# A change to a kernel

A Trainium2 kernel in Tile. Each change is traced through the code before it is run; then its result is given, and at the end why.

## The inputs

The reference program's inputs, by name, type and shape:

~~~text
x: float32 [32, 128, 2048]
cond_128: float32 [32, 128]
fside_S_0: float32 [128]
L0_cond_W0: float32 [128, 128]
L0_cond_b0: float32 [128]
L0_cond_W1: float32 [128, 128]
L0_cond_b1: float32 [128]
L0_cond_W2: float32 [128, 8]
L0_cond_b2: float32 [8]
L0_cond_weight: float32 [8, 128, 128, 1]
L0_cond_bias_k: float32 [8, 128]
L0_ffn_W: float32 [2048, 2048]
L0_ffn_bias: float32 [2048]
L0_ffn_A: float32 [16, 16, 2048]
L0_ffn_Bf: float32 [16, 2048, 16]
L0_ffn_coeffs: float32 [16]
L0_ffn_scales: float32 [16]
L1_cond_weight: float32 [128, 32, 9]
L1_cond_c_weight: float32 [128, 128]
L1_ffn_up: float32 [16, 128, 512]
L1_ffn_down: float32 [16, 512, 128]
L1_ffn_perm: int32 [2048]
~~~

## The kernel

This version passes the check below.

~~~python
from contextlib import ExitStack
import concourse.bass as bass
import concourse.tile as tile
from concourse import mybir
from concourse.masks import make_identity
from concourse._compat import with_exitstack
FP = mybir.dt.float32
I32 = mybir.dt.int32
AF = mybir.ActivationFunctionType
ALU = mybir.AluOpType
AX = mybir.AxisListType
PSUM = bass.MemoryType.PSUM
DRAM = bass.MemoryType.DRAM
P = 128
B = 32
L = 2048
QW = 512
KEXP = 8
GR = 4
GC = 32
TAPS = 9
NPH = 4
NK = 4
NM = QW // NK
NQ = QW // 2
NCH = L // P
NH = 16
MC = 4
GB = 4
NG = B // GB
GT = GB * P
SLOTS = 24
SMALLS = (
    ("cond", B), ("W0", P), ("b0", 1), ("W1", P), ("b1", 1), ("W2", KEXP), ("b2", KEXP),
    ("bias_k", KEXP), ("cw", GR * P), ("fside", GR),
)
ROUNDS = ("P1", "P2", "P6", "P7", "P5", "P3", "P4")
THIRD = ("P2", "P6", "P7", "P5", "P3")
SKIP = ()
@with_exitstack
def adaln_ffn_kernel(
    ctx: ExitStack,
    tc: tile.TileContext,
    x: bass.AP,
    xT: bass.AP,
    smalls: bass.AP,
    mixT: bass.AP,
    WT: bass.AP,
    fbias: bass.AP,
    A: bass.AP,
    BfT: bass.AP,
    coeffs: bass.AP,
    toep: bass.AP,
    ffw: bass.AP,
    perm: bass.AP,
    out: bass.AP,
):
    nc = tc.nc
    dram = ctx.enter_context(tc.tile_pool(name="dram", bufs=1, space=DRAM))
    const = ctx.enter_context(tc.tile_pool(name="const", bufs=1))
    agp = ctx.enter_context(tc.tile_pool(name="agp", bufs=2))
    big = ctx.enter_context(tc.tile_pool(name="big", bufs=SLOTS))
    psum = ctx.enter_context(tc.tile_pool(name="psum", bufs=1, space=PSUM))
    banks = [psum.tile([P, QW], FP, name=f"bank{i}", tag=f"bank{i}") for i in range(8)]
    def slot(name, shape=(P, L)):
        return big.tile(list(shape), FP, name=name, tag="s")
    def bank():
        return banks.pop(0)
    def done(*ps):
        banks.extend(ps)
    def halves(t):
        return [t[:, r * NQ : (r + 1) * NQ] for r in range(2)]
    def scratch(name, shape=(P, L)):
        return dram.tile(list(shape), FP, name=name, tag=name)
    hx_d = [scratch(f"hx_d{g}", (L, 2, GT)) for g in range(NG)]
    wb_d = {
        (kh, oh, kc): scratch(f"wb_d{kh}{oh}{kc}")
        for kh in range(2) for oh in range(2) for kc in range(4)
    }
    t2_d = {kc: scratch(f"t2_d{kc}") for kc in range(4)}
    t3_d = {kc: scratch(f"t3_d{kc}") for kc in range(4)}
    w1_d = scratch("w1_d", (1, L))
    red_d = scratch("red_d", (P, L // GC))
    tw_d = scratch("tw_d")
    te_d = scratch("te_d", (P, KEXP * P))
    ag_d = [scratch(f"ag_d{i}") for i in range(B // NCH)]
    part_d = {
        (n, g): scratch(f"{n}_d{g}")
        for n in ("s1", "s2", "s3", "p1", "u1", "u2", "u3", "c00", "c01", "c10", "c11")
        for g in range(NG)
    }
    ident = const.tile([B, B], FP, name="ident", tag="ident")
    make_identity(nc, ident)
    mix = const.tile([P, KEXP, P], FP, name="mix", tag="mix")
    att_bc = const.tile([P, B * KEXP], FP, name="att_bc", tag="att_bc")
    aggb = const.tile([P, B], FP, name="aggb", tag="aggb")
    ctxb = const.tile([P, GR, B], FP, name="ctxb", tag="ctxb")
    ctx34 = const.tile([P, GR, B], FP, name="ctx34", tag="ctx34")
    pos = const.tile([P, NH], I32, name="pos", tag="pos")
    row = const.tile([P, NH], I32, name="row", tag="row")
    orow = const.tile([P, NG, NH], I32, name="orow", tag="orow")
    wsc = const.tile([P, 2], FP, name="wsc", tag="wsc")
    cs = const.tile([P, 4], FP, name="cs", tag="cs")
    a_sb = [slot(f"a_sb{h}", (P, 2, 2, 4, P)) for h in range(2)]
    bf_sb = [slot(f"bf_sb{h}", (P, 2, 2, QW)) for h in range(2)]
    def a_load(h, k0, k1):
        for ki in range(2):
            i0 = (2 * h + ki) * QW
            nc.sync.dma_start(
                a_sb[h][:, :, ki, k0:k1].rearrange("p c k i -> p c (k i)"),
                A[:, :, i0 + k0 * P : i0 + k1 * P],
            )
    def a_scale(h, k0, k1):
        for c in range(2):
            cols = a_sb[h][:, c, :, k0:k1]
            nc.vector.tensor_scalar(cols, cols, wsc[:, c : c + 1], None, ALU.mult)
    def b_load(h, q, o0=0, n=QW):
        i0 = (2 * h + q) * QW + o0
        nc.sync.dma_start(bf_sb[h][:, :, q, o0 : o0 + n], BfT[:, :, i0 : i0 + n])
    def warm_up():
        t = slot("warm", (P, QW))
        nc.vector.memset(t, 0.0)
        pw = bank()
        for _ in range(2):
            nc.tensor.matmul(pw, lhsT=t[:, 0:P], rhs=t, start=True, stop=True)
        done(pw)
    wsum = slot("wsum", (P, 2, 2, QW))
    def w_load(kh, oh, kc):
        t = slot(f"w_{kh}{oh}{kc}", (P, 2, 2, QW))
        nc.sync.dma_start(t.rearrange("p k o c -> p (k o c)"), WT[kh, oh, kc])
        return t
    def w_store(k, t):
        nc.gpsimd.dma_start(wb_d[k], t.rearrange("p k o c -> p (k o c)"))
    def w_make(k, t, between=lambda: None):
        kh, oh, kc = k
        for oi in range(2):
            for ki in range(2):
                pw = bank()
                n = QW // 2 if k == (0, 0, 0) and oi == 0 else QW
                for o0 in range(0, QW, n):
                    for c in range(2):
                        nc.tensor.matmul(
                            pw[:, o0 : o0 + n], lhsT=a_sb[kh][:, c, ki, kc],
                            rhs=bf_sb[oh][:, c, oi, o0 : o0 + n], start=(c == 0), stop=(c == 1),
                        )
                nc.vector.tensor_tensor(t[:, ki, oi], pw, t[:, ki, oi], ALU.add)
                done(pw)
                between()
        w_store(k, t)
    def a_combine(kh, tt):
        s = slot(f"sa_{kh}", (P, 4, 4, P))
        x11, x12, x21, x22 = (a_sb[kh][:, c, ki] for ki in range(2) for c in range(2))
        tt(s[:, 0], x21, x22, ALU.add)
        tt(s[:, 1], s[:, 0], x11, ALU.subtract)
        tt(s[:, 2], x11, x21, ALU.subtract)
        tt(s[:, 3], x12, s[:, 1], ALU.subtract)
        return {
            "P1": x11, "P2": x12, "P3": s[:, 3], "P4": x22,
            "P5": s[:, 0], "P6": s[:, 1], "P7": s[:, 2],
        }
    def b_combine(oh, tt):
        t = slot(f"tb_{oh}", (P, 4, QW))
        b11, b12, b21, b22 = (bf_sb[oh][:, c, oi] for c in range(2) for oi in range(2))
        parts = [
            (t[:, 0], b12, b11), (t[:, 1], b22, t[:, 0]), (t[:, 2], b22, b12), (t[:, 3], b21, t[:, 1])
        ]
        def part():
            if parts:
                tt(*parts.pop(0), ALU.subtract)
        return part, {
            "P1": b11, "P2": b21, "P3": b22, "P4": t[:, 3],
            "P5": t[:, 0], "P6": t[:, 1], "P7": t[:, 2],
        }
    def w_make_two(ks, ts, sa, tb):
        pxs, pys, pzs = ([bank() for _ in ks] for _ in range(3))
        def product(n, ps, first, last, ki, oi):
            for (_, _, kc), p, t in zip(ks, ps, ts):
                nc.tensor.matmul(
                    p, lhsT=sa[n][:, kc], rhs=tb[n], start=first, stop=last, skip_group_check=True
                )
                nc.vector.tensor_tensor(t[:, ki, oi], p, t[:, ki, oi], ALU.add)
        product("P1", pxs, True, False, 0, 0)
        product("P2", pzs, True, True, 0, 0)
        done(*pzs)
        product("P6", pxs, False, False, 0, 1)
        product("P5", pys, True, False, 1, 1)
        product("P7", pxs, False, False, 1, 1)
        product("P3", pys, False, True, 0, 1)
        done(*pys)
        product("P4", pxs, False, True, 1, 0)
        done(*pxs)
        for k, t in zip(ks, ts):
            w_store(k, t)
    def row_sums(oh, t):
        for ki in range(2):
            nc.vector.tensor_tensor(wsum[:, oh], wsum[:, oh], t[:, ki], ALU.add)
    def inner_weights(name, ts, between=lambda kc: None):
        t1, t2, t4 = (slot(f"{name}_t{k}", (P, 4, QW)) for k in (1, 2, 4))
        tt = nc.gpsimd.tensor_tensor
        for kc, t in enumerate(ts):
            between(kc)
            b11, b12, b21, b22 = (t[:, ki, oi] for ki in range(2) for oi in range(2))
            tt(t1[:, kc], b12, b11, ALU.subtract)
            tt(t2[:, kc], b22, t1[:, kc], ALU.subtract)
            tt(t4[:, kc], b21, t2[:, kc], ALU.subtract)
        for t in ts:
            tt(t[:, 0, 1], t[:, 1, 1], t[:, 0, 1], ALU.subtract)
        return {
            "t4": t4,
            "P1": [t[:, 0, 0] for t in ts], "P2": [t[:, 1, 0] for t in ts],
            "P3": [t[:, 1, 1] for t in ts], "P7": [t[:, 0, 1] for t in ts],
            "P4": [t4[:, kc] for kc in range(4)], "P5": [t1[:, kc] for kc in range(4)],
            "P6": [t2[:, kc] for kc in range(4)],
        }
    def x_load(g, tp, kh):
        t = slot(f"xt_{g}{tp}{kh}", (P, 2, 2, QW))
        nc.sync.dma_start(t.rearrange("p k s c -> p (k s c)"), xT[g, tp, kh])
        return t
    def part_load(n, g, shape=(P, 2, 2, QW)):
        t = slot(f"{n}_{g}", shape)
        nc.sync.dma_start(t.rearrange("p k s c -> p (k s c)"), part_d[n, g])
        return t
    def part_store(n, g, t, eng=nc.gpsimd):
        eng.dma_start(part_d[n, g], t.rearrange("p k s c -> p (k s c)"))
    def pieces(out, a, b, op):
        for i in range(2):
            for j in range(2):
                nc.gpsimd.tensor_tensor(out[:, i, j], a[:, i, j], b[:, i, j], op)
    def x_loads(r, g):
        return {
            "P1": lambda: [x_load(g, 0, 0)],
            "P2": lambda: [x_load(g, 0, 1)],
            "P6": lambda: [x_load(g, 1, 0), x_load(g, 1, 1), x_load(g, 0, 0)],
            "P7": lambda: [part_load("s3", g)] if g > 1 else [x_load(g, 0, 0), x_load(g, 1, 0)],
            "P5": lambda: [part_load("s1", g)],
            "P4": lambda: [x_load(g, 1, 1)],
            "P3": lambda: [x_load(g, 0, 1), part_load("s2", g)],
        }[r]()
    def x_combine(r, g, ts):
        a = ts[0]
        tt = nc.gpsimd.tensor_tensor
        if r == "P6":
            b, c, a = ts
            pieces(b, b, c, ALU.add)
            part_store("s1", g, b, nc.scalar)
            pieces(a, b, a, ALU.subtract)
            part_store("s2", g, a, nc.scalar)
        elif len(ts) > 1:
            pieces(a, a, ts[1], ALU.subtract)
        xa[steps.index((r, g))] = a
        s = slot(f"s_{r}{g}", (P, 4, QW))
        a11, a12, a21, a22 = a[:, 0, 0], a[:, 1, 0], a[:, 0, 1], a[:, 1, 1]
        tt(s[:, 0], a21, a22, ALU.add)
        tt(s[:, 1], s[:, 0], a11, ALU.subtract)
        tt(s[:, 2], a11, a21, ALU.subtract)
        tt(s[:, 3], a12, s[:, 1], ALU.subtract)
        return {
            "P1": a11, "P2": a12, "P3": s[:, 3], "P4": a22,
            "P5": s[:, 0], "P6": s[:, 1], "P7": s[:, 2],
        }
    xa = {}
    ADDED = {
        "P1": [(None, "p1")],
        "P2": [("p1", "c00")],
        "P6": [("p1", "u1")],
        "P7": [("u1", "u2")],
        "P5": [("u1", "u3"), ("u2", "c11")],
        "P4": [("u2", "c10")],
        "P3": [("u3", "c01")],
    }
    def multiply(r, g, lhs, rhs, olds, between):
        px, py, pz = bank(), bank(), bank()
        accs = olds if olds[0] is not None else [slot(f"m_{r}{g}", (P, 2, 2, QW))]
        fresh = set()
        def add(si, oi, ps):
            for acc in accs:
                to = acc[:, si, oi]
                if olds[0] is not None or (si, oi) in fresh:
                    nc.vector.tensor_tensor(to, ps, to, ALU.add)
                else:
                    nc.scalar.copy(to, ps)
            fresh.add((si, oi))
        def product(k, ps, first, last):
            for kc in range(4):
                nc.tensor.matmul(
                    ps, lhsT=lhs[k][:, bass.ts(kc, P)], rhs=rhs[k][kc],
                    start=first and kc == 0, stop=last and kc == 3, skip_group_check=True,
                )
        product("P1", px, True, False)
        add(0, 0, px)
        between(0)
        product("P2", pz, True, True)
        add(0, 0, pz)
        done(pz)
        between(1)
        product("P6", px, False, False)
        add(0, 1, px)
        between(2)
        product("P5", py, True, False)
        add(1, 1, py)
        between(3)
        product("P7", px, False, False)
        add(1, 1, px)
        between(4)
        product("P3", py, False, True)
        add(0, 1, py)
        done(py)
        between(5)
        product("P4", px, False, True)
        add(1, 0, px)
        done(px)
        for (_, new), acc in zip(ADDED[r], accs):
            part_store(new, g, acc, nc.sync)
    def third_weights(name, rhs):
        ops, quarters = [], []
        for i, k in enumerate(("P2", "P4")):
            t = slot(f"{name}_q{i}", (P, 4, 2, NQ))
            q = {"P1": [], "P2": [], "P3": [], "P4": [], "P5": [], "P6": [], "P7": []}
            for kc in range(2):
                (r11, r12), (r21, r22) = (halves(rhs[k][2 * h + kc]) for h in range(2))
                for n, r in zip(q, (r11, r21, r22, t[:, 3, kc], t[:, 0, kc], t[:, 1, kc], t[:, 2, kc])):
                    q[n].append(r)
                if i == 0:
                    tt = nc.gpsimd.tensor_tensor
                    tt(t[:, 0, kc], r12, r11, ALU.subtract)
                    tt(t[:, 1, kc], r22, t[:, 0, kc], ALU.subtract)
                    tt(t[:, 2, kc], r22, r12, ALU.subtract)
                    tt(t[:, 3, kc], r21, t[:, 1, kc], ALU.subtract)
            quarters.append(q)
        (r11, r12), (r21, r22) = (
            [rhs["t4"][:, 2 * h : 2 * h + 2, n * NQ : (n + 1) * NQ] for n in range(2)]
            for h in range(2)
        )
        ops = [
            (t[:, 0], r12, r11), (t[:, 1], r22, t[:, 0]), (t[:, 2], r22, r12), (t[:, 3], r21, t[:, 1])
        ]
        return quarters, ops
    def in_pair(r, g):
        return r in THIRD and (r, g // 2) not in SKIP
    def third_inputs(i, eng):
        (x11, x12), (x21, x22) = (
            [xa[n][:, 1, :, h * NQ : (h + 1) * NQ] for h in range(2)] for n in (i, i + 1)
        )
        tt = eng.tensor_tensor
        t = slot(f"sq_{i}", (P, 4, 2, NQ))
        tt(t[:, 0], x21, x22, ALU.add)
        tt(t[:, 1], t[:, 0], x11, ALU.subtract)
        tt(t[:, 2], x11, x21, ALU.subtract)
        tt(t[:, 3], x12, t[:, 1], ALU.subtract)
        return {
            "P1": x11, "P2": x12, "P3": t[:, 3], "P4": x22,
            "P5": t[:, 0], "P6": t[:, 1], "P7": t[:, 2],
        }
    def multiply_third(r, g, lhs, rhs, olds, between, quarters, sq):
        px, py = bank(), bank()
        if sq:
            qx, qy, qz = bank(), bank(), bank()
            both = [held.pop(), olds]
        def add(si, oi, ps):
            for acc in olds:
                nc.vector.tensor_tensor(acc[:, si, oi], ps, acc[:, si, oi], ALU.add)
        def product(k, ps, first, last):
            for kc in range(4):
                nc.tensor.matmul(
                    ps, lhsT=lhs[k][:, bass.ts(kc, P)], rhs=rhs[k][kc],
                    start=first and kc == 0, stop=last and kc == 3, skip_group_check=True,
                )
        def quarter(k, ps, first, last, *to):
            if not sq:
                return
            for i, out in enumerate(halves(ps)):
                for kc in range(2):
                    nc.tensor.matmul(
                        out, lhsT=sq[k][:, i, bass.ts(kc, P)], rhs=quarters[i][k][kc],
                        start=first and i == 0 and kc == 0, stop=last and i == 1 and kc == 1,
                        skip_group_check=True,
                    )
            for b, h in to:
                for acc in both[b]:
                    part = acc[:, :, 0, h * NQ : (h + 1) * NQ]
                    nc.vector.tensor_tensor(
                        part, ps.rearrange("p (s n) -> p s n", s=2), part, ALU.add
                    )
        product("P1", px, True, False)
        add(0, 0, px)
        between(0)
        quarter("P1", qx if sq else None, True, False, (0, 0))
        quarter("P2", qz if sq else None, True, True, (0, 0))
        if sq:
            done(qz)
        product("P5", py, True, False)
        add(1, 1, py)
        between(1)
        quarter("P6", qx if sq else None, False, False, (0, 1))
        quarter("P5", qy if sq else None, True, False, (1, 1))
        product("P6", px, False, False)
        add(0, 1, px)
        between(2)
        quarter("P7", qx if sq else None, False, False, (1, 1))
        quarter("P3", qy if sq else None, False, True, (0, 1))
        if sq:
            done(qy)
        product("P3", py, False, True)
        add(0, 1, py)
        done(py)
        between(3)
        quarter("P4", qx if sq else None, False, True, (1, 0))
        if sq:
            done(qx)
        product("P7", px, False, True)
        add(1, 1, px)
        add(1, 0, px)
        done(px)
        between(4)
        between(5)
        if not sq:
            held.append(olds)
            return
        for b, accs in enumerate(both):
            for (_, new), acc in zip(ADDED[r], accs):
                part_store(new, g - 1 + b, acc, nc.sync)
    held = []
    def outer_weights(r, kc):
        def get(d):
            t = slot(f"wo_{r}{kc}", (P, 2, 2, QW))
            nc.sync.dma_start(t.rearrange("p k o c -> p (k o c)"), d)
            return t
        def w(kh, oh):
            return wb_d[kh, oh, kc]
        srcs = {
            "P6": [w(1, 1), w(0, 1), w(0, 0)],
            "P7": [t3_d[kc]],
            "P5": [w(0, 1), w(0, 0)],
            "P4": [w(1, 0), t2_d[kc]],
            "P3": [w(1, 1)],
        }[r]
        ts = [get(d) for d in srcs]
        def combine():
            def keep(d, t):
                nc.scalar.dma_start(d[kc], t.rearrange("p k o c -> p (k o c)"))
            if len(ts) > 1:
                pieces(ts[0], ts[0], ts[1], ALU.subtract)
            if len(ts) > 2:
                keep(t3_d, ts[0])
                pieces(ts[2], ts[0], ts[2], ALU.add)
                keep(t2_d, ts[2])
            return ts[-1 if len(ts) > 2 else 0]
        return combine
    ags = {}
    late, ins, pms, xgs, x1ts, va, vb, hts, open_ = {}, {}, {}, {}, {}, {}, {}, {}, {}
    def mixed_kernel(b, ks):
        if ks[0] == 0:
            ags[b] = agp.tile([P, P], FP, name=f"ags_{b}", tag="ag")
        ag = ags[b]
        for k in ks:
            att = att_bc[:, b * KEXP + k : b * KEXP + k + 1]
            if k == 0:
                nc.vector.tensor_scalar(ag, mix[:, 0], att, None, ALU.mult)
            else:
                nc.vector.scalar_tensor_tensor(ag, mix[:, k], att, ag, ALU.mult, ALU.add)
        if ks[-1] == KEXP - 1:
            nc.scalar.dma_start(ag_d[b // NCH][:, bass.ts(b % NCH, P)], ags.pop(b))
    def mix_loads(b):
        g, tp, s = b // GB, b % GB // 2, b % 2
        ag = agp.tile([P, P], FP, name=f"agl_{b}", tag="ag")
        nc.sync.dma_start(ag, ag_d[b // NCH][:, bass.ts(b % NCH, P)])
        u = slot(f"u_{b}", (P, NPH, QW))
        for oh in range(2):
            nc.sync.dma_start(
                u[:, 2 * oh : 2 * oh + 2].rearrange("p o c -> p (o c)"),
                part_d[f"c{tp}{oh}", g][:, s * 1024 : (s + 1) * 1024],
            )
        xt = slot(f"x_{b}", (P, NPH, QW))
        nc.sync.dma_start(xt.rearrange("p f n -> p (f n)"), x[b])
        ins[b] = u, xt, ag
    def mix_bias(b):
        xt = ins[b][1]
        for f in range(NPH):
            nc.gpsimd.tensor_tensor(xt[:, f], xt[:, f], late["fb"][:, f], ALU.add)
    def mix_begin(b):
        pms[b] = [bank() for f in range(NPH)]
        for f, pm in enumerate(pms[b]):
            nc.scalar.mul(pm, late["w1"][:, f], aggb[:, b : b + 1])
    def mix_work(b):
        u, xt, ag = ins.pop(b)
        c, j = divmod(b, 2)
        if j == 0:
            xgs[c] = [slot(f"xg_{c}_{i}", (P, 2, 2, QW)) for i in range(2)]
        for f, pm in enumerate(pms.pop(b)):
            nc.tensor.matmul(
                pm, lhsT=ag, rhs=u[:, f], start=False, stop=True, skip_group_check=True
            )
            nc.vector.tensor_tensor(xt[:, f], pm, xt[:, f], ALU.add)
            done(pm)
            for i in range(2):
                nc.sync.dma_start(
                    xgs[c][i][f * GC : (f + 1) * GC, :, j], xt[i * 2 * GC : (i + 1) * 2 * GC, f]
                )
    def store(c, o, h, t):
        g, j = c // 2, c % 2
        nc.sync.dma_start(
            hx_d[g][:, o, j * 2 * P : (j + 1) * 2 * P].rearrange(
                "(p h s) t -> p h s t", h=2, s=2 * NM // GC
            )[:, h],
            t.rearrange("p k s j r c -> p (k s) (j r c)"),
        )
    def rows_tile(name):
        return slot(name, (P, 2, NM // GC, 2, GR, GC))
    def rows(t, k, i, v):
        for r in range(2):
            nc.vector.transpose(
                t[:, k, :, :, 2 * i + r].rearrange("p s j c -> p j s c"),
                v[:, r].rearrange("p j (s c) -> p j s c", c=GC),
            )
    def residual_rows(c, j, h):
        if j == 0:
            x1ts[c, h] = rows_tile(f"x1t_{c}{h}")
        t = x1ts[c, h]
        for k in range(2):
            for i in range(2):
                n0 = (2 * h + k) * NM
                nc.vector.transpose(
                    t[:, k, :, j, 2 * i : 2 * i + 2].rearrange("p s r c -> p r s c"),
                    xgs[c][i][:, :, j, n0 : n0 + NM].rearrange("p r (s c) -> p r s c", c=GC),
                )
        if j == 1:
            store(c, 1, h, x1ts.pop((c, h)))
    def conv_inputs(c, i, part):
        xg = xgs[c][i].rearrange("p r j n -> p (r j) n")
        d = [xg[:, :, k * NM : (k + 1) * NM] for k in range(NK)]
        tt, stt = nc.vector.tensor_tensor, nc.vector.scalar_tensor_tensor
        low, high = xg[:, :, 0 : 2 * NM], xg[:, :, 2 * NM : 4 * NM]
        if i == 0 and part == 0:
            vb[c] = slot(f"vb_{c}", (P, 2, 2, 4 * NM))
        if part < 2:
            if part == 0:
                va[c, i] = slot(f"va_{c}{i}", (P, 4, 4 * NM))
            v = [va[c, i][:, q].rearrange("p (r m) -> p r m", r=4) for q in range(4)]
            oes = [
                vb[c][:, h].rearrange("p q (r m) -> p (q r m)", r=4).rearrange(
                    "p (r k m) -> p r (k m)", r=4, k=2
                )
                for h in (1 - i, i)
            ]
            (o0, e0), (o1, e1) = ((t[:, :, 0:NM], t[:, :, NM : 2 * NM]) for t in oes)
            if part == 0:
                stt(oes[0], low, -4.0, high, ALU.mult, ALU.add)
                tt(v[0], e0, o0, ALU.add)
                tt(oes[1], high, low, ALU.subtract)
                stt(v[2], o1, 2.0, e1, ALU.mult, ALU.add)
            else:
                tt(v[1], e0, o0, ALU.subtract)
                stt(v[3], o1, -2.0, e1, ALU.mult, ALU.add)
        else:
            v0, v5 = (vb[c][:, i, q].rearrange("p (r m) -> p r m", r=4) for q in range(2))
            stt(v0, d[1], -5.0, d[3], ALU.mult, ALU.add)
            stt(v5, d[2], -1.25, d[0], ALU.mult, ALU.add)
            w0, w5 = v0[:, :, 1:NM], v5[:, :, 0 : NM - 1]
            stt(w0, d[3][:, :, 0 : NM - 1], 4.0, w0, ALU.mult, ALU.add)
            stt(w5, d[0][:, :, 1:NM], 0.25, w5, ALU.mult, ALU.add)
    def conv_product(ps, k, i, v, first, last):
        for r, (out, rhs) in enumerate(zip(halves(ps), halves(v))):
            w = late["tw"][:, k - 1] if 1 <= k <= 4 else late["te"][:, k // 5]
            nc.tensor.matmul(
                out, lhsT=w[:, 2 * i + r], rhs=rhs,
                start=first and r == 0, stop=last and r == 1, skip_group_check=True,
            )
    def biased(out, ps, c, i, bias, scale):
        for r in range(2):
            for j in range(2):
                part = slice((2 * r + j) * NM, (2 * r + j + 1) * NM)
                b = 2 * c + j
                nc.scalar.activation(
                    out[:, part], ps[:, part], AF.Identity,
                    bias=bias[:, 2 * i + r, b : b + 1], scale=scale,
                )
    def conv_tile(c, i, name):
        return agp.tile([P, QW], FP, name=f"{name}_{c}{i}", tag=name, bufs=1)
    def conv_begin(c, i):
        px, py = bank(), bank()
        v = va[c, i]
        conv_product(px, 1, i, v[:, 0], True, False)
        conv_product(py, 3, i, v[:, 2], True, False)
        q, s = conv_tile(c, i, "cq"), conv_tile(c, i, "cs")
        biased(q, px, c, i, ctxb, 2.0)
        nc.scalar.mul(s, py, 2.0)
        open_[c, i] = px, py, q, s
    def conv_middle(c, i):
        px, py, q, s = open_[c, i]
        v = va[c, i]
        conv_product(px, 2, i, v[:, 1], False, False)
        conv_product(py, 4, i, v[:, 3], False, True)
        r = conv_tile(c, i, "cr")
        biased(r, py, c, i, ctxb, 2.0)
        nc.vector.tensor_tensor(q, q, px, ALU.subtract)
        nc.vector.tensor_tensor(s, s, py, ALU.subtract)
        nc.vector.tensor_tensor(v[:, 2], px, r, ALU.add)
        done(py)
        open_[c, i] = px, q, s, r
    def conv_end(c, i):
        px, q, s, r = open_.pop((c, i))
        y = va[c, i]
        pd = bank()
        conv_product(pd, 5, i, vb[c][:, i, 1], True, True)
        conv_product(px, 0, i, vb[c][:, i, 0], False, True)
        stt = nc.vector.scalar_tensor_tensor
        nc.vector.tensor_tensor(y[:, 1], q, s, ALU.add)
        stt(q, s, 4.0, q, ALU.mult, ALU.add)
        nc.vector.tensor_tensor(y[:, 3], pd, q, ALU.add)
        biased(y[:, 0], px, c, i, ctx34, 1.0)
        done(pd, px)
        stt(y[:, 0], r, 0.25, y[:, 0], ALU.mult, ALU.add)
    def conv_rows(c, i):
        if i == 0:
            hts[c] = [rows_tile(f"ht_{c}{h}") for h in range(2)]
        y = va.pop((c, i))
        for k in (1, 2, 3, 0):
            rows(hts[c][k // 2], k % 2, i, y[:, k].rearrange("p (r j m) -> p r j m", r=2, j=2))
        if i == 1:
            for h, t in enumerate(hts.pop(c)):
                store(c, 0, h, t)
    def stage(k, f):
        for c in range(B // 2):
            n = k - (8 * c - 21)
            if -2 <= n <= 9:
                f(c, n)
    def stage_first(c, n):
        if n in (-2, 1):
            mix_loads(2 * c + (n == 1))
        if n in (-1, 2):
            mix_bias(2 * c + (n == 2))
    def stage_second(c, n):
        if n in (6, 9):
            conv_middle(c, int(n == 9))
        if n in (5, 8):
            conv_inputs(c, int(n == 8), 1)
        if n in (0, 2):
            mix_begin(2 * c + n // 2)
    def stage_third(k):
        stage(k, third_products)
        stage(k, third_rest)
    def third_products(c, n):
        if n in (5, 8):
            conv_begin(c, int(n == 8))
        if n in (6, 9):
            conv_end(c, int(n == 9))
        if n in (0, 2):
            mix_work(2 * c + n // 2)
    def third_rest(c, n):
        if n in (6, 9):
            conv_rows(c, int(n == 9))
        if n == 3:
            residual_rows(c, 0, 0)
            residual_rows(c, 0, 1)
        if n in (4, 5, 7, 8):
            conv_inputs(c, int(n > 5), 2 * (n in (5, 8)))
        if n in (4, 5):
            residual_rows(c, 1, n - 4)
        if n == 8:
            xgs.pop(c)
    ws = []
    t_ring, gl_ring = [], []
    def rings():
        for i in range(3):
            t = slot(f"t_{i}", (P, 2, 2, GT))
            t_ring.extend(t[:, j] for j in range(2))
        for i in range(2):
            t = slot(f"gl_{i}", (P, MC, GT))
            gl_ring.extend(t[:, m] for m in range(MC))
    def gather(g, h, t):
        nc.gpsimd.indirect_dma_start(
            out=t.rearrange("p k t -> p (k t)"), out_offset=None,
            in_=hx_d[g].rearrange("l k t -> l (k t)"),
            in_offset=bass.IndirectOffsetOnAxis(ap=row[:, h : h + 1], axis=0),
        )
    def gather_two(k):
        for i in range(2):
            ts[k + i] = t_ring.pop(0)
            gather(*heads[k + i], ts[k + i])
    def ffn_up(g, h, t):
        gl = [gl_ring.pop(0) for m in range(MC)]
        w = ws[h // 2][:, h % 2]
        for m in range(MC):
            pu = bank()
            nc.tensor.matmul(
                pu, lhsT=w[:, m * P : (m + 1) * P], rhs=t[:, 0], start=True, stop=True
            )
            nc.scalar.activation(gl[m], pu, AF.Gelu)
            done(pu)
        return gl
    def ffn_down(g, h, gl, t):
        pd = bank()
        w = ws[h // 2][:, h % 2]
        for m in range(MC):
            nc.tensor.matmul(
                pd, lhsT=w[:, (MC + m) * P : (MC + m + 1) * P], rhs=gl[m],
                start=(m == 0), stop=(m == MC - 1),
            )
        gl_ring.extend(gl)
        nc.vector.tensor_tensor(t[:, 1], pd, t[:, 1], ALU.add)
        done(pd)
        nc.gpsimd.indirect_dma_start(
            out=out, out_offset=bass.IndirectOffsetOnAxis(ap=orow[:, g, h : h + 1], axis=0),
            in_=t[:, 1], in_offset=None,
        )
        t_ring.append(t)
    def pair(k):
        t = slot(f"ws{k}", (P, 2, 8 * P))
        nc.sync.dma_start(t.rearrange("p h w -> p (h w)"), ffw[k])
        ws.append(t)
    def late_loads():
        late["tw"] = slot("tw_l", (P, 4, GR, P))
        nc.sync.dma_start(late["tw"].rearrange("p k r c -> p (k r c)"), tw_d)
        late["w1"] = slot("w1", (P, NPH, QW))
        nc.sync.dma_start(late["w1"].rearrange("p f n -> p (f n)"), w1_d.to_broadcast([P, L]))
        late["fb"] = slot("fb", (P, NPH, QW))
        nc.sync.dma_start(
            late["fb"].rearrange("p f n -> p (f n)"), fbias.to_broadcast([P, L])
        )
    def small():
        sm = slot("small")
        used = [0]
        def take(rows, cols):
            used[0] += cols
            return sm[0:rows, used[0] - cols : used[0]]
        cond_s, w0, b0s, w1, b1s, w2, b2s, bk, cw, fb = (take(P, n) for _, n in SMALLS)
        nc.scalar.dma_start(sm[:, 0 : used[0]], smalls)
        nc.scalar.dma_start(pos, perm)
        nc.scalar.dma_start(mix, mixT)
        h0, h1 = take(P, B), take(P, B)
        lg, ex, att = (take(B, KEXP) for _ in range(3))
        mx, su, rs = (take(B, 1) for _ in range(3))
        adiag = take(B, B * KEXP)
        ones = take(P, P)
        nc.gpsimd.memset(ones, 1.0)
        yield
        p0 = bank()
        nc.tensor.matmul(p0[:, :B], lhsT=w0, rhs=cond_s, start=True, stop=True)
        nc.scalar.activation(h0, p0[:, :B], AF.Gelu, bias=b0s)
        done(p0)
        yield
        p1 = bank()
        nc.tensor.matmul(p1[:, :B], lhsT=w1, rhs=h0, start=True, stop=True)
        nc.scalar.activation(h1, p1[:, :B], AF.Gelu, bias=b1s)
        done(p1)
        yield
        p2 = bank()
        nc.tensor.matmul(p2[:B, :KEXP], lhsT=h1, rhs=w2, start=True, stop=True)
        nc.vector.tensor_tensor(lg, p2[:B, :KEXP], b2s[0:B], ALU.add)
        done(p2)
        nc.vector.tensor_reduce(mx, lg, AX.X, ALU.max)
        nc.vector.tensor_scalar(lg, lg, mx, None, ALU.subtract)
        nc.scalar.activation(ex, lg, AF.Exp)
        nc.vector.tensor_reduce(su, ex, AX.X, ALU.add)
        nc.vector.reciprocal(rs, su)
        nc.vector.tensor_scalar(att, ex, rs, None, ALU.mult)
        nc.vector.tensor_tensor(
            adiag.rearrange("b (c k) -> b c k", k=KEXP),
            ident.unsqueeze(2).to_broadcast([B, B, KEXP]),
            att.unsqueeze(1).to_broadcast([B, B, KEXP]),
            ALU.mult,
        )
        yield
        p3 = bank()
        nc.tensor.matmul(p3[:, : B * KEXP], lhsT=ones[0:B], rhs=adiag, start=True, stop=True)
        nc.vector.tensor_copy(att_bc, p3[:, : B * KEXP])
        done(p3)
        ab = att_bc.rearrange("p (b k) -> p b k", k=KEXP)
        nc.vector.tensor_scalar(aggb, ab[:, :, 0], bk[:, 0:1], None, ALU.mult)
        for k in range(1, KEXP):
            nc.vector.scalar_tensor_tensor(
                aggb, ab[:, :, k], bk[:, k : k + 1], aggb, ALU.mult, ALU.add
            )
        for r in range(GR):
            p4 = bank()
            nc.tensor.matmul(
                p4[:, :B], lhsT=cw[:, r * P : (r + 1) * P], rhs=cond_s, start=True, stop=True
            )
            nc.vector.tensor_scalar(ctxb[:, r], p4[:, :B], fb[:, r : r + 1], None, ALU.add)
            done(p4)
        nc.vector.tensor_scalar(ctx34, ctxb, 0.75, None, ALU.mult)
        nc.vector.tensor_scalar(row, pos, 3, 9, ALU.bitwise_and, ALU.logical_shift_left)
        nc.vector.tensor_scalar(
            orow[:, 0], pos, 0x1FC, None, ALU.bitwise_and
        )
        nc.vector.tensor_scalar(orow[:, 1], pos, 9, None, ALU.logical_shift_right)
        nc.vector.tensor_tensor(row, row, orow[:, 0], ALU.add)
        nc.vector.tensor_tensor(row, row, orow[:, 1], ALU.add)
        for g in range(NG):
            nc.vector.tensor_scalar(orow[:, g], pos, g * L, None, ALU.add)
        yield
        while len(made) < 16:
            yield
        wsq = slot("wsq", (P, NPH, 16, GC))
        red, four = take(P, 4 * 16), take(GC, 4 * 4 * 16)
        col, line = take(GC, 4 * 16), take(GC, 4 * 16)
        for o in range(NPH):
            nc.vector.transpose(wsq[:, o].rearrange("p j c -> p (j c)"), wsum[:, o // 2, o % 2])
            nc.vector.tensor_reduce(red[:, o * 16 : (o + 1) * 16], wsq[:, o], AX.X, ALU.add)
        yield
        nc.scalar.dma_start(red_d, red)
        yield
        nc.scalar.dma_start(
            four.rearrange("c (g j) -> c g j", g=4), red_d.rearrange("(g c) j -> c g j", g=4)
        )
        yield
        nc.vector.tensor_reduce(col, four.rearrange("c (g j) -> c j g", g=4), AX.X, ALU.add)
        nc.vector.transpose(line, col)
        yield
        nc.scalar.dma_start(
            w1_d.rearrange("u (h j c) -> (u j) h c", h=2, c=GC),
            line.rearrange("j (h c) -> j h c", c=GC),
        )
        yield
        tw, t1 = slot("tw", (P, 4, GR, P)), slot("t1", (P, 4, GR, P))
        nc.sync.dma_start(t1[:, 0:3], toep)
        yield
        yield
        T0, T1, T2 = (t1[:, i] for i in range(3))
        stt = nc.vector.scalar_tensor_tensor
        nc.vector.tensor_tensor(tw[:, 1], T0, T2, ALU.add)
        nc.scalar.mul(tw[:, 1], tw[:, 1], -1 / 6)
        yield
        stt(tw[:, 0], T1, -1 / 6, tw[:, 1], ALU.mult, ALU.add)
        stt(tw[:, 1], T1, 1 / 6, tw[:, 1], ALU.mult, ALU.add)
        yield
        stt(tw[:, 3], T2, 4.0, T0, ALU.mult, ALU.add)
        nc.scalar.mul(tw[:, 3], tw[:, 3], 1 / 12)
        yield
        stt(tw[:, 2], T1, 1 / 6, tw[:, 3], ALU.mult, ALU.add)
        stt(tw[:, 3], T1, -1 / 6, tw[:, 3], ALU.mult, ALU.add)
        nc.sync.dma_start(tw_d, tw.rearrange("p k r c -> p (k r c)"))
        yield
        nc.scalar.mul(T0, T0, 0.25)
        nc.scalar.mul(T1, T2, 4.0)
        nc.sync.dma_start(te_d, t1[:, 0:2].rearrange("p k r c -> p (k r c)"))
        yield
    ctx.enter_context(tc.manual_schedule())
    made = []
    blocks = [
        (kh, oh, kc) for kh, oh in ((0, 0), (0, 1), (1, 1), (1, 0)) for kc in range(4)
    ]
    steps = [(r, g) for r in ROUNDS for g in range(NG)]
    warm_up()
    nc.sync.dma_start(cs, coeffs)
    nc.vector.tensor_tensor(wsc, cs[:, 0:2], cs[:, 2:4], ALU.mult)
    a_load(0, 0, 1)
    a_scale(0, 0, 1)
    b_load(0, 0, 0, QW // 2)
    b_load(0, 0, QW // 2, QW // 2)
    b_load(0, 1)
    a_load(0, 1, 4)
    a_scale(0, 1, 4)
    wt = {k: w_load(*k) for k in blocks[0:2]}
    xs = {0: [x_load(0, 0, 0)]}
    for k in blocks[2:4]:
        wt[k] = w_load(*k)
    for q in range(2):
        b_load(1, q)
    for k in blocks[4:6]:
        wt[k] = w_load(*k)
    nc.gpsimd.memset(wsum, 0.0)
    lhs, sa, tb = {}, {}, {}
    sa[0] = a_combine(0, nc.gpsimd.tensor_tensor)
    first = [wt.pop(k) for k in blocks[0:4]]
    part, tb[1] = b_combine(1, nc.vector.tensor_tensor)
    def make_first(kc):
        t = first[kc]
        if kc == 3:
            w_make(blocks[kc], t, part)
        else:
            w_make(blocks[kc], t)
        made.append(blocks[kc])
        if kc == 2:
            lhs[0] = x_combine(*steps[0], xs.pop(0))
        nc.gpsimd.tensor_tensor(wsum[:, 0, 1], wsum[:, 0, 1], t[:, 0, 1], ALU.add)
    rhs = inner_weights("P1", first, make_first)
    a_load(1, 0, 4)
    unsummed, unsummed_first = [], list(first)
    olds = {}
    chain = small()
    nxt, waiting, ts = {}, {}, {}
    heads = [(g, h) for g in range(NG) for h in range(NH)]
    def olds_load(i):
        r, g = steps[i]
        olds[i] = [old and part_load(old, g) for old, _ in ADDED[r]]
    for i, (r, g) in enumerate(steps):
        ri = i // NG
        last_round = ri + 1 == len(ROUNDS)
        if i + 1 < len(steps):
            if i + 1 not in xs:
                xs[i + 1] = x_loads(*steps[i + 1])
            if not last_round:
                lhs[i + 1] = x_combine(*steps[i + 1], xs.pop(i + 1))
                if r in THIRD and g == 0:
                    quarters, quarter_ops = third_weights(r, rhs)
                if in_pair(r, g) and g % 2 == 0 and g > 0 and r != "P6":
                    sq = third_inputs(i, nc.gpsimd)
        if i == 0:
            olds_load(0)
        if i + 1 < len(steps) and not last_round:
            olds_load(i + 1)
        ahead = i + 2 < len(steps) and ri > 0 and not last_round
        if ahead and steps[i + 2][0] != "P6":
            xs[i + 2] = x_loads(*steps[i + 2])
        if g == NG - (1 if ri else 2) and ri < len(ROUNDS) - 1:
            nxt = inner_weights(ROUNDS[ri + 1], [nxt[kc] for kc in range(4)])
        if ri == 0:
            ks = blocks[4 + 2 * g : 6 + 2 * g]
            if ks:
                two = [wt.pop(k) for k in ks]
                w_make_two(ks, two, sa[ks[0][0]], tb[ks[0][1]])
                made.extend(ks)
                if g == 1:
                    a_scale(1, 0, 4)
                    sa[1] = a_combine(1, nc.gpsimd.tensor_tensor)
                if g == 3:
                    part, tb[0] = b_combine(0, nc.gpsimd.tensor_tensor)
                    for _ in range(4):
                        part()
                for k, t in zip(ks, two):
                    unsummed.append((k[1], t))
                    if k[:2] == (1, 0):
                        nxt[k[2]] = t
        elif ri + 1 < len(ROUNDS):
            for k, combine in waiting.items():
                nxt[k] = combine()
            waiting = {}
            if 2 <= g < 6:
                waiting[g - 2] = outer_weights(ROUNDS[ri + 1], g - 2)
        if last_round and g == 0:
            late_loads()
        if last_round and g == 2:
            late["te"] = mix.rearrange("p (k r) c -> p k r c", k=2)
            nc.sync.dma_start(mix.rearrange("p k c -> p (k c)"), te_d)
        k0 = 3 * (g - NG)
        if last_round:
            stage(k0, stage_first)
        def between(j):
            b = (ri - 1) * (NG - 2) + g + 1 if ri > 0 else g - (NG - 2)
            if (g in range(1, NG - 1) if ri > 0 else g >= NG - 2) and b < B and j < KEXP // 2:
                mixed_kernel(b, (2 * j, 2 * j + 1))
            if ri == 0 and j == 2:
                for k in blocks[6 + 2 * g : 8 + 2 * g]:
                    wt[k] = w_load(*k)
            if r in THIRD and j < 4 and quarter_ops:
                nc.vector.tensor_tensor(*quarter_ops.pop(0), ALU.subtract)
            if j == 3 and ahead and steps[i + 2][0] == "P6":
                xs[i + 2] = x_loads(*steps[i + 2])
            if ri == 0 and j in (1, 3) and unsummed:
                row_sums(*unsummed.pop())
            if ri == 0 and j == 5 and unsummed_first:
                t = unsummed_first.pop(0)
                tt = nc.vector.tensor_tensor
                tt(wsum[:, 0, 0], wsum[:, 0, 0], t[:, 0, 0], ALU.add)
                tt(wsum[:, 0], wsum[:, 0], t[:, 1], ALU.add)
            if last_round:
                if j == 3 and i + 1 < len(steps):
                    lhs[i + 1] = x_combine(*steps[i + 1], xs.pop(i + 1))
                    olds_load(i + 1)
                if j in (2, 4):
                    stage(k0 + j // 2, stage_first)
                if j % 2:
                    stage_third(k0 + j // 2)
                else:
                    stage(k0 + j // 2, stage_second)
        if ri == 0 and g > 1:
            other = x_load(g, 1, 0)
        if in_pair(r, g):
            multiply_third(
                r, g, lhs.pop(i), rhs, olds.pop(i), between, quarters, sq if g % 2 else None
            )
        else:
            multiply(r, g, lhs.pop(i), rhs, olds.pop(i), between)
        if ri == 0 and g > 1:
            pieces(other, xa[i], other, ALU.subtract)
            part_store("s3", g, other)
        xa.pop(i - 1, None)
        if in_pair(r, g) and g % 2 == 0 and (g == 0 or r == "P6"):
            sq = third_inputs(i, nc.vector)
        next(chain, None)
        if i > 5:
            next(chain, None)
        if last_round and g >= 6:
            pair(g - 6)
        if last_round and g == 7:
            rings()
            gather_two(0)
        if g == NG - 1 and ri + 1 < len(ROUNDS):
            rhs = nxt
            nxt = {}
    before = None
    for k, (g, h) in enumerate(heads):
        if k % 2 == 0 and k + 2 < len(heads):
            gather_two(k + 2)
        stage(k, stage_first)
        if k % 2 == 0 and k // 2 + 2 < NH // 2:
            pair(k // 2 + 2)
        t = ts.pop(k)
        gl = ffn_up(g, h, t)
        stage(k, stage_second)
        if before is not None:
            ffn_down(*before)
        stage_third(k)
        before = (g, h, gl, t)
    ffn_down(*before)
def kernel(**inputs):
    import numpy as np
    import concourse.bacc as bacc
    from concourse.bass_utils import run_bass_kernel_spmd
    a = {k: np.asarray(v) for k, v in inputs.items()}
    order = np.arange(L).reshape(NM, NK, NPH).transpose(2, 1, 0).ravel()
    chan = np.arange(P).reshape(2, 2, GC).transpose(0, 2, 1).ravel()
    cw = a["L1_cond_weight"].reshape(GR, GC, GC, TAPS)
    toep = np.zeros((NPH, GC, 3, GR, NPH, GC), cw.dtype)
    for i in range(NPH):
        for j in range(NPH):
            for s in range(3):
                k = NPH * (s - 1) + i - j + TAPS // 2
                if 0 <= k < TAPS:
                    toep[i, :, s, :, j, :] = cw[:, :, :, k].transpose(2, 0, 1)
    WT = a["L0_ffn_W"].T[:, order].reshape(2, 2, 4, P, 2, 2, QW)
    xT = a["x"].reshape(NG, 2, 2, P, 2, 2, 4, P)
    down = a["L1_ffn_down"].reshape(NH, MC, P, P).transpose(0, 2, 1, 3).reshape(NH, P, MC * P)
    ffw = np.concatenate([a["L1_ffn_up"], down], axis=2)
    cw1 = a["L1_cond_c_weight"].T.reshape(P, GR, 1, GC)
    smalls = {
        "cond": a["cond_128"].T,
        "W0": a["L0_cond_W0"],
        "b0": a["L0_cond_b0"],
        "W1": a["L0_cond_W1"],
        "b1": a["L0_cond_b1"],
        "W2": a["L0_cond_W2"],
        "b2": np.tile(a["L0_cond_b2"], (P, 1)),
        "bias_k": a["L0_cond_bias_k"].T[chan],
        "cw": np.tile(cw1, (1, 1, NPH, 1)),
        "fside": np.tile(a["fside_S_0"].reshape(GR, GC).T, (NPH, 1)),
    }
    laid = {
        "x": a["x"][:, chan][:, :, order],
        "xT": xT.transpose(0, 1, 4, 7, 5, 2, 6, 3).reshape(NG, 2, 2, P, L),
        "smalls": np.concatenate([smalls[n].reshape(P, w) for n, w in SMALLS], axis=1),
        "mixT": a["L0_cond_weight"][..., 0].transpose(2, 0, 1)[:, :, chan],
        "WT": WT.transpose(0, 4, 2, 3, 1, 5, 6).reshape(2, 2, 4, P, L),
        "fbias": a["L0_ffn_bias"].reshape(1, L)[:, order],
        "A": a["L0_ffn_A"].reshape(2, P, L).transpose(1, 0, 2),
        "BfT": a["L0_ffn_Bf"].transpose(0, 2, 1).reshape(2, P, L).transpose(1, 0, 2)[:, :, order],
        "coeffs": np.concatenate(
            [np.repeat(a[f"L0_ffn_{n}"], 16).reshape(2, P).T for n in ("coeffs", "scales")], axis=1
        ),
        "toep": toep.reshape(P, 3, GR, P),
        "ffw": ffw.reshape(NH // 2, 2, P, 8 * P).transpose(0, 2, 1, 3).reshape(NH // 2, P, L),
        "perm": a["L1_ffn_perm"].reshape(NH, P).T,
    }
    nc = bacc.Bacc("TRN2", target_bir_lowering=False, num_devices=1)
    arrays, args = {}, []
    for name, v in laid.items():
        v = np.ascontiguousarray(v)
        arrays[f"in_{name}"] = v
        args.append(
            nc.dram_tensor(f"in_{name}", v.shape, mybir.dt.from_np(v.dtype), kind="ExternalInput").ap()
        )
    args.append(nc.dram_tensor("out_0", (NG * L, GT), FP, kind="ExternalOutput").ap())
    with tile.TileContext(nc) as tc:
        adaln_ffn_kernel(tc, *args)
    r = run_bass_kernel_spmd(nc, [arrays], core_ids=[0])
    o = r.results[0]["out_0"].reshape(NG, L, GB, P)
    return np.ascontiguousarray(o.transpose(0, 2, 3, 1)).reshape(B, P, L)
~~~

## The check

Each version is built for the chip and then run in the instruction-level simulator with its race detector on. The run must end, and the outputs must be finite and agree with the reference within bounds. A version can fail by a data race, a semaphore race, a deadlock, NaN or inf, wrong values, a read of memory that it has not written, or a refusal by the build. The simulator fills memory that was never written with NaN and refuses most reads of bytes that still belong to an earlier tile. Tile gives a tile its slot at its first write; tiles of one tag take their slots in the order in which the code first writes them, while other ready work may be reordered; a deadlock over slots is found when the kernel is built.

## Change 1, to the kernel above

~~~diff
--- before.py
+++ after.py
@@ -86,7 +86,7 @@
     ag_d = [scratch(f"ag_d{i}") for i in range(B // NCH)]
     part_d = {
         (n, g): scratch(f"{n}_d{g}")
-        for n in ("s1", "s2", "s3", "p1", "u1", "u2", "u3", "c00", "c01", "c10", "c11")
+        for n in ("s1", "s2", "s3", "c00", "c01", "c10", "c11")
         for g in range(NG)
     }
     ident = const.tile([B, B], FP, name="ident", tag="ident")
@@ -259,27 +259,39 @@
             "P5": s[:, 0], "P6": s[:, 1], "P7": s[:, 2],
         }
     xa = {}
-    ADDED = {
-        "P1": [(None, "p1")],
-        "P2": [("p1", "c00")],
-        "P6": [("p1", "u1")],
-        "P7": [("u1", "u2")],
-        "P5": [("u1", "u3"), ("u2", "c11")],
-        "P4": [("u2", "c10")],
-        "P3": [("u3", "c01")],
+    SUMS = {
+        "P1": (None, ("c00", "c01"), None),
+        "P2": (None, ("c00",), ALU.add),
+        "P6": (None, ("c01",), ALU.add),
+        "P7": ("c01", ("c11", "c10"), None),
+        "P5": (None, ("c01", "c11"), ALU.add),
+        "P3": (None, ("c01",), ALU.add),
+        "P4": (None, ("c10",), ALU.add),
     }
-    def multiply(r, g, lhs, rhs, olds, between):
+    def sum_store(r, g, acc):
+        for n in SUMS[r][1]:
+            if SUMS[r][2]:
+                nc.gpsimd.dma_start(
+                    part_d[n, g], acc.rearrange("p k s c -> p (k s c)"), accum_op=SUMS[r][2]
+                )
+            else:
+                part_store(n, g, acc, nc.sync)
+    def put(acc, fresh, si, oi, ps):
+        to = acc[:, si, oi]
+        if (si, oi) in fresh:
+            nc.vector.tensor_tensor(to, ps, to, ALU.add)
+        else:
+            nc.scalar.copy(to, ps)
+            fresh.update([(si, oi), (si, oi, 0), (si, oi, 1)])
+    def begin(r, g, old):
+        if old is not None:
+            return old, {(si, oi, *h) for si in range(2) for oi in range(2) for h in ((), (0,), (1,))}
+        return slot(f"m_{r}{g}", (P, 2, 2, QW)), set()
+    def multiply(r, g, lhs, rhs, old, between):
         px, py, pz = bank(), bank(), bank()
-        accs = olds if olds[0] is not None else [slot(f"m_{r}{g}", (P, 2, 2, QW))]
-        fresh = set()
+        acc, fresh = begin(r, g, old)
         def add(si, oi, ps):
-            for acc in accs:
-                to = acc[:, si, oi]
-                if olds[0] is not None or (si, oi) in fresh:
-                    nc.vector.tensor_tensor(to, ps, to, ALU.add)
-                else:
-                    nc.scalar.copy(to, ps)
-            fresh.add((si, oi))
+            put(acc, fresh, si, oi, ps)
         def product(k, ps, first, last):
             for kc in range(4):
                 nc.tensor.matmul(
@@ -309,8 +321,7 @@
         product("P4", px, False, True)
         add(1, 0, px)
         done(px)
-        for (_, new), acc in zip(ADDED[r], accs):
-            part_store(new, g, acc, nc.sync)
+        stores.append((r, g, acc))
     def third_weights(name, rhs):
         ops, quarters = [], []
         for i, k in enumerate(("P2", "P4")):
@@ -351,14 +362,14 @@
             "P1": x11, "P2": x12, "P3": t[:, 3], "P4": x22,
             "P5": t[:, 0], "P6": t[:, 1], "P7": t[:, 2],
         }
-    def multiply_third(r, g, lhs, rhs, olds, between, quarters, sq):
+    def multiply_third(r, g, lhs, rhs, old, between, quarters, sq):
         px, py = bank(), bank()
+        acc, fresh = begin(r, g, old)
         if sq:
             qx, qy, qz = bank(), bank(), bank()
-            both = [held.pop(), olds]
+            both = [held.pop(), (acc, fresh)]
         def add(si, oi, ps):
-            for acc in olds:
-                nc.vector.tensor_tensor(acc[:, si, oi], ps, acc[:, si, oi], ALU.add)
+            put(acc, fresh, si, oi, ps)
         def product(k, ps, first, last):
             for kc in range(4):
                 nc.tensor.matmul(
@@ -376,11 +387,22 @@
                         skip_group_check=True,
                     )
             for b, h in to:
-                for acc in both[b]:
-                    part = acc[:, :, 0, h * NQ : (h + 1) * NQ]
+                acc, fresh = both[b]
+                part = acc[:, :, 0, h * NQ : (h + 1) * NQ]
+                new = [si for si in range(2) if (si, 0, h) not in fresh]
+                if not new:
                     nc.vector.tensor_tensor(
                         part, ps.rearrange("p (s n) -> p s n", s=2), part, ALU.add
                     )
+                    continue
+                for si, p in enumerate(halves(ps)):
+                    if si in new:
+                        nc.scalar.copy(part[:, si], p)
+                        fresh.add((si, 0, h))
+                    else:
+                        nc.vector.tensor_tensor(part[:, si], p, part[:, si], ALU.add)
+                if {(1, 0, 0), (1, 0, 1)} <= fresh:
+                    fresh.add((1, 0))
         product("P1", px, True, False)
         add(0, 0, px)
         between(0)
@@ -414,12 +436,11 @@
         between(4)
         between(5)
         if not sq:
-            held.append(olds)
+            held.append((acc, fresh))
             return
-        for b, accs in enumerate(both):
-            for (_, new), acc in zip(ADDED[r], accs):
-                part_store(new, g - 1 + b, acc, nc.sync)
-    held = []
+        for b, (acc, _) in enumerate(both):
+            stores.append((r, g - 1 + b, acc))
+    held, stores = [], []
     def outer_weights(r, kc):
         def get(d):
             t = slot(f"wo_{r}{kc}", (P, 2, 2, QW))
@@ -883,7 +904,7 @@
     heads = [(g, h) for g in range(NG) for h in range(NH)]
     def olds_load(i):
         r, g = steps[i]
-        olds[i] = [old and part_load(old, g) for old, _ in ADDED[r]]
+        olds[i] = SUMS[r][0] and part_load(SUMS[r][0], g)
     for i, (r, g) in enumerate(steps):
         ri = i // NG
         last_round = ri + 1 == len(ROUNDS)
@@ -978,6 +999,9 @@
         xa.pop(i - 1, None)
         if in_pair(r, g) and g % 2 == 0 and (g == 0 or r == "P6"):
             sq = third_inputs(i, nc.vector)
+        for what in stores:
+            sum_store(*what)
+        stores.clear()
         next(chain, None)
         if i > 5:
             next(chain, None)
~~~

### Trace

1. The diff, hunk by hunk.
- `part_d` loses the DRAM tiles `p1`, `u1`, `u2`, `u3`.
- `ADDED` becomes `SUMS`. `sum_store` writes `c00`, `c01`, `c10`, `c11` by a plain `nc.sync` DMA or a GpSimd DMA with `accum_op=ALU.add`. `put` and `begin` track written blocks in `fresh`. `m_{r}{g}` (tag `s`) is taken in every round but P7.
- `multiply` appends to `stores`.
- `multiply_third` takes one `(acc, fresh)` per step.
- `quarter` gains ScalarE copies from halves of banks `qx`, `qy`, `qz`.
- `held` keeps `(acc, fresh)`, and the pair goes to `stores`.
- `olds_load` loads only `c01`, for P7.
- The main loop calls `sum_store` after each step.

2. Are the sums the same? Let Pn be the product of round n. Old code: c00 = P1+P2, u1 = P1+P6, u2 = u1+P7, u3 = u1+P5, c11 = u2+P5, c01 = u3+P3, c10 = u2+P4. New code, in the order P1, P2, P6, P7, P5, P3, P4:
- P1 stores c00 = c01 = P1.
- P2 gives c00 = P1+P2, and P6 gives c01 = u1.
- P7 loads c01, adds, and stores c11 = c10 = u2.
- P5 gives c01 = u3 and c11 = u2+P5.
- P3 gives c01 = u3+P3, and P4 gives c10 = u2+P4.

All four agree, and each tile has a plain store before its first accumulate.

3. Does `multiply` read an unwritten block? P1 and P4 start with an empty `fresh`. The adds run (0,0) copy, (0,0) add, (0,1) copy, (1,1) copy, (1,1) add, (0,1) add, (1,0) copy. All four blocks are written before the store.

4. Is the name `acc` shadowed? `acc, fresh = both[b]` inside `quarter` makes both names local to `quarter`, assigned before use. The `add` closure still sees the outer pair. `for b, (acc, _) in enumerate(both)` rebinds `acc` only after the last `add`.

5. Even g (`sq` is None), say P2 with g = 0. `add(0, 0)`, `add(1, 1)` and `add(0, 1)` copy, `add(0, 1)` and `add(1, 1)` add, and `add(1, 0)` copies. Each copy marks the block and both halves, so `held` gets four written blocks.

6. Odd g, say P2 with g = 1. The targets (0,0) and (0,1) have b = 0, the full tile, so `new` is empty and the old add runs. On the own tile, `add(0, 0, px)` copies first.
- `quarter("P5", …, (1, 1))`: h = 1, `new` = [1]. Columns 256:512 of `acc[:, 0, 0]` get an add, and those of `acc[:, 1, 0]` get a copy that marks (1,0,1).
- `quarter("P7", …, (1, 1))`: both keys are present, so it adds.
- `quarter("P4", …, (1, 0))`: h = 0, `new` = [1]. Columns 0:256 of `acc[:, 1, 0]` are copied, and `fresh.add((1, 0))` follows.
- `add(1, 0, px)` finds (1,0) and adds onto 512 written columns.

`halves(ps)[si]` is the same split as `"p (s n) -> p s n"` with s = 2, shape [128, 256], which matches `part[:, si]`. In P7, `begin` fills all 12 keys (`*h` over `()`, `(0,)`, `(1,)`), so every update is an add onto the loaded c01.

7. Do the PSUM readers collide? In step 6 VectorE reads half 0 of `qy` and ScalarE reads half 1 of the same bank, with no data dependence. The Trainium skill, page "PSUM — Partial Sum Buffer", states that two engines reading disjoint columns of one bank and quadrant still collide. Each bank is one tile, `bank{i}`, and Tile serializes any same-bank pair of two engines within a tensor. That orders this pair, and also the ScalarE copy against the next accumulating matmul into `px` or `qy`. A fp32 ScalarE copy from PSUM to SBUF is legal.

8. Do the written-bits still suit `mix_begin`? It seeds banks from ScalarE and relies on `start=False`. No `bank()`, `done()` or matmul line changes, so the bank sequence and the flags stay as they were.

9. Is the accumulating DMA legal and ordered? The Trainium skill, page "DMA: Bandwidth & Descriptors", ties accumulate to GpSimd, which issues it here. Source and destination are fp32 [128, 2048], each element named once. The page also warns that a write landing during an accumulate is lost. Each accumulate names the pool tile `part_d[n, g]` as its destination, so Tile draws write-after-write and write-after-read edges. For c01 of g = 0 the chain is store (i = 0), accumulate (end of i = 17), load (i = 23), accumulate (i = 33), accumulate (i = 41). The builder's handling of `accum_op` is not printed.

10. Does deferring the store put a read ahead of its writer? `olds_load(i + 1)` for P7 g = 0 runs at the top of i = 23, after i = 17. For g = 7 it runs at i = 30, after i = 23. In the last round, k0 = 3(g − 8) and n = k − 8c + 21.
- c = 0: n = −2 at k = −23, which is g = 0, j = 2, `stage(k0 + 1, stage_first)`. It loads b = 0 with tp = 0, so c00 and c01, which are final.
- c = 1: n = −2 at k = −15, the top of g = 3. It loads b = 2 with tp = 1, so c10 of g = 0, issued at the end of step g = 0.
- c = 3: k = 1, after the loop.

Every c10 accumulate is traced before its reader.

11. Does the GpSimd queue block on itself? The accumulate at the end of step i waits for the last VectorE or ScalarE update of that step. Those need matmuls of step i, whose inputs from GpSimd came from work traced earlier. In the last round `x_combine` for i + 1 is traced at j = 3, ahead of the store. `pieces(other, …)` and `third_inputs` also precede it. The GpSimd work of step i + 1 stands behind it and feeds only later steps, so the chain points forward.

12. Do 24 slots suffice? Outside P1 and P4, the old code first wrote the accumulators of step i + 1 at the top of step i, two of them in P5. The new code takes one, at its first copy within the step. P1 keeps one `m_` tile but reads it twice, and the second store is traced at the end of the step. A new slot may wait on a release by a GpSimd store. That store was traced earlier and depends on earlier work only (step 11). At most a pair and the next step's tile are live, against two per step before in P5. In P4 with g > 0 the tile is taken at the start of its own step rather than at j = 3 of the previous one. Peak demand does not rise.

13. No fault was found. The riskiest new access is the accumulate into `part_d["c01", g]` beside the P7 load, closed by the shared tracked tile in `nc.gpsimd.dma_start(part_d[n, g], …)`. Next is the split read of `qy`, closed by one tile per bank. The remaining doubt is how the builder and the race detector treat `accum_op`. The version is expected to pass.

Verdict before the run: it passes the check (chance of passing: 80 in 100).

### Result

The version deadlocked.

~~~text
DeadlockException: Deadlock detected!
Tile m_P67_2299 (needed by I-2304, InstTensorCopy from kernel.py::284) is waiting for a slot of tag 's' of pool 'big' (bufs=24); all of that tag's slots are held by P6_q0_1727, P6_q1_1736, P6_t2_1622, P6_t4_1623, P7_t1_2280, P7_t2_2281, P7_t4_2282, c01_0_2274, m_P66_2223, s_P67_2214, s_P70_2269, sq_22_2260, wo_P60_1233, wo_P61_1298, wo_P62_1405, wo_P63_1465, wo_P70_1891, wo_P71_1956, wo_P72_2055, wo_P73_2120, xt_000_2219, xt_100_2276, xt_110_2278, xt_700_2188.
If the tiles on a line above must be live at the same time, raise bufs= for their tag or give some of them another tag.
  line 1088, in kernel: with tile.TileContext(nc) as tc:
~~~

## Trying a fix

The copy that waits is the first write of `m_P67`, the accumulator of step i = 23. All 24 slots are held. Before that copy the same step writes `s_P70`, `c01_0`, `xt_100`, `xt_110`, `P7_t1`, `P7_t2` and `P7_t4`, inputs of later steps that release nothing yet. `m_P66` and the remaining P6 weights need step 23 to advance, which that copy blocks. The old `olds_load(23)` wrote `p1_7` at the top of step 22, ahead of them all. With `None` in `SUMS`, `begin` leaves the first write to `put`. A repair must claim the slot at the old place without restoring the partial loads. `olds_load` serves P2, P6, P5, P3 and P4 alike; P1 always claimed its slot inside `multiply`.

~~~diff
--- before.py
+++ after.py
@@ -290,5 +290,5 @@
     def multiply(r, g, lhs, rhs, old, between):
         px, py, pz = bank(), bank(), bank()
-        acc, fresh = begin(r, g, old)
+        acc, fresh = old
         def add(si, oi, ps):
             put(acc, fresh, si, oi, ps)
@@ -365,5 +365,5 @@
     def multiply_third(r, g, lhs, rhs, old, between, quarters, sq):
         px, py = bank(), bank()
-        acc, fresh = begin(r, g, old)
+        acc, fresh = old
         if sq:
             qx, qy, qz = bank(), bank(), bank()
@@ -905,5 +905,8 @@
     def olds_load(i):
         r, g = steps[i]
-        olds[i] = SUMS[r][0] and part_load(SUMS[r][0], g)
+        old = SUMS[r][0]
+        olds[i] = begin(r, g, old and part_load(old, g))
+        if old is None and r != "P1":
+            nc.gpsimd.memset(olds[i][0][:, 0, 0, 0:1], 0.0)
     for i, (r, g) in enumerate(steps):
         ri = i // NG
~~~

The one-column memset gives `m_P67` its slot before the prefetches, so `P7_t4` waits instead, and the products of step 23 free `P6_t2` for it. The copies overwrite the column, so the sums stay. The slot order matches the old kernel, with one accumulator fewer in P5. The risk is GpSimd: its memset may wait for a slot ahead of combines and accumulating stores, most tightly in P4. The handling of `accum_op` is also still unseen. Passing is more likely than not. Chance of passing: 70 in 100.

The patched version passed the check.

The run confirms that an early claim of the slot closes the fault; the patched version was not run on a chip. The patch cures it: the plain sums, stores and accumulates of the change stay. It gives up the late claim, so each accumulator outside P1 and P7 holds a slot from the step before, and adds a small GpSimd write. No run tested the memset of any one round alone, so the need for those outside P6 is not proven. The try's "must claim the slot at the old place" says too much: a first write in step 23 itself, ahead of the tiles of `inner_weights`, was not tried.

## Why change 1 failed

The deciding rule is Tile's, not a skill page's: a slot is given at the first write, and tiles of one tag are first written in code order. The original was short of slots in this step too. It was protected because `part_load("p1", 7)` wrote the accumulator a step ahead, which left the next round's weights from `inner_weights` to wait, and step 23 does not need those.

The cycle is real.

On a chip. The build stops while the instructions are being ordered, so no program exists and nothing reaches a chip.

The trace in hindsight. Step 12 went wrong. It counted accumulators only and closed with "Peak demand does not rise." The count does hold, at 27 tiles in this step: the 24 in the message, the waiting accumulator, and `xt_600` and `P6_t1`, whose last uses in step 23 do not need the copy. But 27 exceeds `SLOTS = 24`, so what mattered was which tiles waited. The step noted that the first write moved "within the step" and assumed that this was harmless.

"A new slot may wait on a release by a GpSimd store" that "depends on earlier work only" is false at i = 23: the tile in `held` is stored only at the end of that step. Step 11 missed this too, since "the chain points forward" followed data only and left out the copy's wait for a slot. Its "feeds only later steps" is also wrong in the last round, where `mix_bias` on GpSimd feeds `mix_work` of the same step, but that has no part in this fault. Nor have two smaller slips. Step 1 lists `qz` among the banks that ScalarE copies from, but its one product goes only to the tile in `held`, whose blocks are all written. Step 12's "at its first copy within the step" leaves out P7, whose `c01` is loaded a step ahead.

Listing the live tiles at `g == NG - (1 if ri else 2)`, where both rounds' weights coexist, would have shown `inner_weights` writing three tiles ahead of the accumulator. The indices in steps 9 and 10 recount correctly. The doubt about `accum_op` in step 13 is answered for the check, since the patched version keeps those DMAs and passes. A pass in the simulator settles nothing about the chip.

To carry over. When a change moves a tile's first write within a shared tag, list the live tiles of that tag, in write order, at each step that the move touches. Where they exceed `bufs`, check that enough of the tiles ahead are freed by work that does not need the ones left waiting.
